# A change to a kernel

A Trainium2 kernel in Tile for eight cores. Each change is traced through the code before it is run; then its result is given, and at the end why.

## The inputs

From the reference program:

~~~python
kernel_name = 'mk_adaln_d1_jaxref_r8_7e01bd'
~~~

The reference program's inputs, by name, type and shape, before any split over the cores:

~~~text
L0_attn_x: bfloat16 [16, 256, 256]
L0_attn_w_qkv: bfloat16 [768, 256]
L0_attn_b_qkv: bfloat16 [768]
L0_attn_w_o: bfloat16 [256, 256]
L0_attn_b_o: bfloat16 [256]
L0_ffn_router_w: bfloat16 [8, 256]
L0_ffn_gate_w: bfloat16 [8, 512, 256]
L0_ffn_up_w: bfloat16 [8, 512, 256]
L0_ffn_down_w: bfloat16 [8, 256, 512]
L0_c: bfloat16 [16, 256]
L0_wmod: bfloat16 [256, 1536]
~~~

## The kernel

This version passes the check below.

~~~python
from concourse import mybir
from concourse.masks import make_identity, make_upper_triangular
BF = mybir.dt.bfloat16
F32 = mybir.dt.float32
I32 = mybir.dt.int32
ACT = mybir.ActivationFunctionType
ALU = mybir.AluOpType
X = mybir.AxisListType.X
P = 128
E = 8
EULER = 2.718281828459045
def input_shard_spec():
    rows = ("core_a", "core_b", "hbm")
    return {"L0_attn_x": (rows, None, None), "L0_c": (rows, None)}
def kernel(tc, ins, outs):
    nc = tc.nc
    V, S, G, T, SY = nc.vector, nc.scalar, nc.gpsimd, nc.tensor, nc.sync
    x, c = ins["L0_attn_x"], ins["L0_c"]
    wqkv, bqkv = ins["L0_attn_w_qkv"], ins["L0_attn_b_qkv"]
    wo, bo = ins["L0_attn_w_o"], ins["L0_attn_b_o"]
    rw, gw, uw, dw = (ins["L0_ffn_router_w"], ins["L0_ffn_gate_w"], ins["L0_ffn_up_w"], ins["L0_ffn_down_w"])
    wmod = ins["L0_wmod"]
    out = outs[0]
    with (
        tc.sbuf_pool(name="const", bufs=1) as cp,
        tc.sbuf_pool(name="work", bufs=2) as wp,
        tc.psum_pool(name="ps", bufs=2) as pp,
    ):
        def ps(tag, dt=F32):
            return pp.tile([P, 512 if dt == F32 else 1024], dt, name=f"ps{tag}" + ("" if dt == F32 else "h"), tag=tag, bufs=4 if tag == "A" else 2)
        x_sb = cp.tile([P, 4, 256], BF, name="x_sb")
        xv = x[:, :, :].rearrange("b (n p) d -> p (b n) d", p=P)
        SY.dma_start(out=x_sb[:, 0:2, :], in_=xv[:, 0:2, :])
        cT = cp.tile([P, 2, 2], BF, name="cT")
        for b in range(2):
            S.dma_start(out=cT[:, :, b], in_=c[b, :].rearrange("(k p) -> p k", p=P), allow_slow_non_contiguous=True)
        wT = cp.tile([P, 2, 768], BF, name="wT")
        SY.dma_start_transpose(out=wT[:], in_=wqkv[:, :])
        wm = [cp.tile([P, 2, 512], BF, name=f"wm{i}") for i in range(3)]
        wmv = wmod[:, :].rearrange("(k p) m -> p k m", p=P)
        S.dma_start(out=wm[0][:], in_=wmv[:, :, 0:512])
        S.dma_start(out=x_sb[:, 2:4, :], in_=xv[:, 2:4, :])
        qkb = cp.tile([P, 2, 4], F32, name="qkb")
        qkb0 = cp.tile([P, 2, 4], BF, name="qkb0")
        V.memset(qkb0[:], 0.0)
        bqk = bqkv[0:512].rearrange("(w t j r) -> j r w t", w=2, t=4, j=4)
        for j in range(4):
            G.dma_start(out=qkb0[32 * j : 32 * j + 16, :, :], in_=bqk[j], allow_slow_non_contiguous=True)
        wo_n = cp.tile([P, 2, 256], BF, name="wo_n")
        S.dma_start(out=wo_n[:], in_=wo[:, :].rearrange("(k p) d -> p k d", p=P))
        for i in range(1, 3):
            S.dma_start(out=wm[i][:], in_=wmv[:, :, 512 * i : 512 * i + 512])
        bo_c = cp.tile([P, 2], BF, name="bo_c")
        S.dma_start(out=bo_c[:], in_=bo[:].rearrange("(k p) -> p k", p=P), allow_slow_non_contiguous=True)
        bv_bc = cp.tile([P, 256], BF, name="bv_bc")
        S.dma_start(out=bv_bc[:], in_=bqkv[512:768].unsqueeze(0).to_broadcast([P, 256]))
        rw_n = cp.tile([8, 256], BF, name="rw_n")
        S.dma_start(out=rw_n[:], in_=rw[:, :])
        gT, uT, dT = [], [], []
        for e in range(E):
            for lst, nm, src, shp in ((gT, "g", gw, [P, 2, 512]), (uT, "u", uw, [P, 2, 512]), (dT, "d", dw, [P, 4, 256])):
                t = cp.tile(shp, BF, name=f"{nm}T{e}")
                SY.dma_start_transpose(out=t[:], in_=src[e])
                lst.append(t)
        wqk = cp.tile([P, 2, 2, 16, 32], BF, name="wqk")
        V.memset(wqk[:], 0.0)
        ident = cp.tile([P, P], BF, name="ident")
        make_identity(nc, ident[:])
        identf = cp.tile([P, P], F32, name="identf")
        V.tensor_copy(identf[:], ident[:])
        upper = cp.tile([P, P], BF, name="upper")
        make_upper_triangular(nc, upper[:])
        onesq = cp.tile([P, P], BF, name="onesq")
        V.memset(onesq[:], 1.0)
        io32 = cp.tile([P, P], I32, name="io32")
        G.iota(io32[:], [[1, P]], base=1, channel_multiplier=0)
        iota1 = cp.tile([P, P], BF, name="iota1")
        V.tensor_copy(iota1[:], io32[:])
        tri = cp.tile([P, 8, 8], F32, name="tri")
        V.memset(tri[:], 0.0)
        for e in range(1, 8):
            V.memset(tri[:, e, 0:e], 1.0)
        mhalf = cp.tile([P, 2], F32, name="mhalf")
        V.memset(mhalf[:], -0.5)
        eul = cp.tile([P, 16], F32, name="eul")
        V.memset(eul[:], EULER)
        vp = [cp.tile([P, 2, 16, 17], BF, name=f"vp{b}") for b in range(2)]
        for b in range(2):
            V.memset(vp[b][:, :, :, 16:17], 1.0)
        one16 = cp.tile([P, 1], F32, name="one16")
        V.tensor_reduce(one16[:], ident[:, 16:P:32], X, ALU.add)
        V.tensor_copy(qkb[:, 0], qkb0[:, 0])
        V.tensor_scalar(qkb[:, 1], qkb0[:, 1], one16[:], None, ALU.add)
        scf = cp.tile([P, 2, 2], F32, name="scf")
        sch = cp.tile([P, 2, 2], BF, name="sch")
        scl = cp.tile([P, 2, 2], BF, name="scl")
        S.activation(scf[:], cT[:], ACT.Silu)
        S.preload_act_table(ACT.Exp)
        V.tensor_copy(sch[:], scf[:])
        V.tensor_tensor(scl[:], scf[:], sch[:], ALU.subtract)
        parts = [(k, s) for k in range(2) for s in (sch, scl)]
        mods = []
        for i in range(3):
            pm = ps("C")
            for m in range(4):
                for n, (k, sc) in enumerate(parts):
                    T.matmul(pm[:, 2 * m : 2 * m + 2], lhsT=wm[i][:, k, 128 * m : 128 * m + 128], rhs=sc[:, k, :], start=n == 0, stop=n == 3)
            md = cp.tile([P, 2, 2, 2], F32, name=f"mod{i}")
            V.tensor_copy(md[:], pm[:, 0:8].rearrange("p (w k b) -> p w k b", w=2, k=2))
            mods.append(md)
        sa, ca, ga_r, sb, cb, gb_r = (mods[i][:, j] for i in range(3) for j in range(2))
        c1 = cp.tile([P, 2, 2, 2], F32, name="c1")
        V.tensor_scalar(c1[:, 0], ca, 1.0, None, ALU.add)
        V.tensor_scalar(c1[:, 1], cb, 1.0, None, ALU.add)
        sh = (sa, sb)
        gab = cp.tile([P, 2, 2, 2], F32, name="gab")
        gaa = cp.tile([P, 2, 2, 2], F32, name="gaa")
        gas = cp.tile([P, 2, 2, 2], F32, name="gas")
        for i, src in enumerate((ga_r, gb_r)):
            V.scalar_tensor_tensor(gaa[:, i], src, -1.0, src, ALU.mult, ALU.max)
            V.tensor_scalar(gas[:, i], src, 0.0, 2.0, ALU.is_ge, ALU.mult)
        V.tensor_scalar(gaa[:], gaa[:], 0.25, None, ALU.max)
        V.scalar_tensor_tensor(gab[:], gas[:], -1.0, gaa[:], ALU.add, ALU.mult)
        ga = gab[:, 0]
        rgc = cp.tile([P, 2, 2], F32, name="rgc")
        V.reciprocal(rgc[:], gab[:, 1])
        gb = cp.tile([P, 2, 256], F32, name="gb")
        rgb = cp.tile([P, 2, 256], F32, name="rgb")
        for dst, src in ((gb, gab[:, 1]), (rgb, rgc[:])):
            pg = ps("A")
            for b in range(2):
                for k in range(2):
                    o = 256 * b + 128 * k
                    T.matmul(pg[:, o : o + 128], lhsT=src[:, k, b : b + 1].to_broadcast([P, P]), rhs=identf[:], start=True, stop=True)
            S.copy(dst[:], pg[:].rearrange("p (b d) -> p b d", b=2))
        for w in range(2):
            for k in range(2):
                V.tensor_copy(wqk[:, w, k, :, 0:16], wT[:, k, 256 * w : 256 * w + 256].rearrange("p (h r) -> p h r", r=16))
        bo1 = cp.tile([P, 2, 256], F32, name="bo1")
        bos = cp.tile([P, 2], F32, name="bos")
        V.tensor_tensor(bo1[:], wo_n[:], bv_bc[:].unsqueeze(1).to_broadcast([P, 2, 256]), ALU.mult)
        V.tensor_reduce(bos[:], bo1[:], X, ALU.add)
        V.tensor_tensor(bos[:], bos[:], bo_c[:], ALU.add)
        bog = cp.tile([P, 2, 2], BF, name="bog")
        V.tensor_tensor(bog[:], ga, bos[:].unsqueeze(2).to_broadcast([P, 2, 2]), ALU.mult)
        woT = []
        for b in range(2):
            wog = wp.tile([P, 2, 256], BF, name="wog")
            for k in range(2):
                V.tensor_scalar(wog[:, k, :], wo_n[:, k, :], ga[:, k, b : b + 1], None, ALU.mult)
            w_ = cp.tile([P, 2, 256], BF, name=f"woT{b}")
            pt = ps("C", BF)
            for t in range(2):
                for k in range(2):
                    T.transpose(pt[:, 256 * t + 128 * k : 256 * t + 128 * k + 128], wog[:, k, 128 * t : 128 * t + 128], ident[:])
            S.copy(w_[:], pt[:, 0:512].rearrange("p (t e) -> p t e", t=2))
            woT.append(w_)
        rT = cp.tile([P, 2, 8], BF, name="rT")
        pr = ps("C", BF)
        for k in range(2):
            T.transpose(pr[:, 8 * k : 8 * k + 8], rw_n[:, 128 * k : 128 * k + 128], ident[0:8, 0:8])
        V.tensor_copy(rT[:], pr[:, 0:16].rearrange("p (k e) -> p k e", k=2))
        def layernorm(b, src, nm):
            st = wp.tile([P, 2, 6], F32, name="st")
            mv = wp.tile([P, 2, 2], F32, name="mv")
            rs = wp.tile([P, 2], F32, name="rs")
            hn = cp.tile([P, 2, 256], BF, name=f"hn{nm}{b}")
            for i in range(2):
                V.bn_stats(st[:, i, :], src[:, i, :])
                V.bn_aggr(mv[:, i, :], st[:, i, :])
            V.tensor_scalar(rs[:], mv[:, :, 1], 1e-5, None, ALU.add)
            G.tensor_tensor(rs[:], rs[:], mhalf[:], ALU.pow)
            for i in range(2):
                V.tensor_scalar(hn[:, i, :], src[:, i, :], mv[:, i, 0:1], rs[:, i : i + 1], ALU.subtract, ALU.mult)
            return hn
        def modulate(dst, src, which, k, b, eng):
            if eng == "act":
                S.activation(dst, src, ACT.Identity, bias=sh[which][:, k, b : b + 1], scale=c1[:, which, k, b : b + 1])
            else:
                V.tensor_scalar(dst, src, c1[:, which, k, b : b + 1], sh[which][:, k, b : b + 1], ALU.mult, ALU.add)
        def transpose_mod(b, hn, which, nm):
            pt = ps("C", BF)
            for k in range(2):
                for i in range(2):
                    T.transpose(pt[:, 256 * k + 128 * i : 256 * k + 128 * i + 128], hn[:, i, 128 * k : 128 * k + 128], ident[:])
            hT = cp.tile([P, 2, 256], BF, name=f"hT{nm}{b}")
            for k in range(2):
                modulate(hT[:, k, :], pt[:, 256 * k : 256 * k + 256], which, k, b, "act" if k == 0 else "dve")
            return hT
        def qkv(b, hT):
            q, k_ = (cp.tile([P, 4, 256], BF, name=f"qk{w}{b}") for w in range(2))
            for hf in range(2):
                for w, o in enumerate((q, k_)):
                    pq = ps("A")
                    for n in range(2):
                        t = 2 * hf + n
                        for k in range(2):
                            T.matmul(pq[:, 256 * n : 256 * n + 256], lhsT=wqk[:, w, k, 4 * t : 4 * t + 4, :], rhs=hT[:, k, :], start=k == 0, stop=k == 1)
                    if w == 0 or b == 1:
                        V.tensor_tensor(o[:, 2 * hf : 2 * hf + 2, :], pq[:].rearrange("p (t q) -> p t q", t=2), qkb[:, w, 2 * hf : 2 * hf + 2].unsqueeze(2).to_broadcast([P, 2, 256]), ALU.add)
                    else:
                        for n in range(2):
                            t = 2 * hf + n
                            S.activation(o[:, t, :], pq[:, 256 * n : 256 * n + 256], ACT.Identity, bias=qkb[:, w, t : t + 1])
            pv = ps("C")
            for i in range(2):
                for k in range(2):
                    T.matmul(pv[:, 256 * i : 256 * i + 256], lhsT=hT[:, k, 128 * i : 128 * i + 128], rhs=wT[:, k, 512:768], start=k == 0, stop=k == 1)
            V.tensor_copy(vp[b][:, :, :, 0:16], pv[:].rearrange("p (i h r) -> p i h r", i=2, r=16))
            return q, k_
        def attention(b, q, k_):
            pts = []
            for h in range(16):
                t, r = h // 4, slice(32 * (h % 4), 32 * (h % 4) + 32)
                sc = ps("A")
                for kt in range(2):
                    T.matmul(sc[:, 256 * kt : 256 * kt + 256], lhsT=k_[r, t, 128 * kt : 128 * kt + 128], rhs=q[r, t, :], start=True, stop=True)
                pT = cp.tile([P, 2, 256], BF, name=f"pT{h}", tag=f"pT{h}", bufs=2)
                S.activation(pT[:], sc[:].rearrange("p (k q) -> p k q", k=2), ACT.Exp, scale=0.25)
                pts.append(pT)
            o_n = cp.tile([P, 2, 16, 16], BF, name=f"on{b}")
            rc = cp.tile([P, 2, 16], F32, name=f"rc{b}")
            for i in range(2):
                po = ps("B")
                pov = po[:, 0:272].rearrange("p (h r) -> p h r", r=17)
                for h in range(16):
                    for kt in range(2):
                        T.matmul(pov[:, h, :], lhsT=pts[h][:, kt, 128 * i : 128 * i + 128], rhs=vp[b][:, kt, h, :], start=kt == 0, stop=kt == 1)
                V.reciprocal(rc[:, i, :], pov[:, :, 16])
                V.tensor_tensor(o_n[:, i], pov[:, :, 0:16], rc[:, i, :].unsqueeze(2).to_broadcast([P, 16, 16]), ALU.mult)
            return o_n, rc
        def attn_out(b, o_n):
            pt = ps("C", BF)
            for k in range(2):
                for i in range(2):
                    T.transpose(pt[:, 256 * k + 128 * i : 256 * k + 128 * i + 128], o_n[:, i, 8 * k : 8 * k + 8, :], ident[:])
            oT = cp.tile([P, 2, 256], BF, name=f"oT{b}")
            V.tensor_copy(oT[:], pt[:, 0:512].rearrange("p (k q) -> p k q", k=2))
            po = ps("C")
            for i in range(2):
                for k in range(2):
                    T.matmul(po[:, 256 * i : 256 * i + 256], lhsT=oT[:, k, 128 * i : 128 * i + 128], rhs=woT[b][:, k, :], start=k == 0, stop=False, skip_group_check=True)
                for k in range(2):
                    o = 256 * i + 128 * k
                    T.matmul(po[:, o : o + 128], lhsT=bog[:, k, b : b + 1].to_broadcast([P, P]), rhs=ident[:], start=False, stop=k == 1, skip_group_check=True)
            x1 = cp.tile([P, 2, 256], F32, name=f"x1{b}")
            V.tensor_tensor(x1[:], po[:].rearrange("p (i d) -> p i d", i=2), x_sb[:, 2 * b : 2 * b + 2, :], ALU.add)
            return x1
        def router(b, h2T):
            pl = ps("C")
            for i in range(2):
                for k in range(2):
                    T.matmul(pl[:, 8 * i : 8 * i + 8], lhsT=h2T[:, k, 128 * i : 128 * i + 128], rhs=rT[:, k, :], start=k == 0, stop=k == 1)
            lg = pl[:, 0:16].rearrange("p (i e) -> p i e", i=2)
            mx = wp.tile([P, 2], F32, name="mx")
            pe = wp.tile([P, 2, 8], F32, name="pe")
            z = wp.tile([P, 2], F32, name="z")
            z9 = wp.tile([P, 2], F32, name="z9")
            a = wp.tile([P, 2, 8, 8], F32, name="cmpa")
            q = wp.tile([P, 2, 8, 8], F32, name="cmpq")
            sx = wp.tile([P, 2, 8], F32, name="sx")
            mask = cp.tile([P, 2, 8], BF, name=f"mask{b}")
            w = cp.tile([P, 2, 8], F32, name=f"w{b}")
            V.tensor_reduce(mx[:], lg, X, ALU.max)
            V.tensor_tensor(pe[:], lg, mx[:].unsqueeze(2).to_broadcast([P, 2, 8]), ALU.subtract)
            G.tensor_tensor(pe[:].rearrange("p i e -> p (i e)"), eul[:], pe[:].rearrange("p i e -> p (i e)"), ALU.pow)
            pj = pe[:].unsqueeze(2).to_broadcast([P, 2, 8, 8])
            pi = pe[:].unsqueeze(3).to_broadcast([P, 2, 8, 8])
            V.tensor_tensor(q[:], pj, pi, ALU.is_equal)
            V.tensor_tensor(a[:], pj, pi, ALU.is_gt)
            V.tensor_tensor(q[:], q[:], tri[:].unsqueeze(1).to_broadcast([P, 2, 8, 8]), ALU.mult)
            V.tensor_reduce(z[:], pe[:], X, ALU.add)
            V.tensor_tensor(a[:], a[:], q[:], ALU.add)
            V.tensor_scalar(z9[:], z[:], 0.9, None, ALU.mult)
            V.tensor_tensor(a[:], a[:], pj, ALU.mult)
            V.reciprocal(z[:], z[:])
            V.tensor_reduce(sx[:], a[:], X, ALU.add)
            V.tensor_tensor(mask[:], sx[:], z9[:].unsqueeze(2).to_broadcast([P, 2, 8]), ALU.is_le)
            V.tensor_tensor(w[:], pe[:], z[:].unsqueeze(2).to_broadcast([P, 2, 8]), ALU.mult)
            V.tensor_tensor(w[:], w[:], mask[:], ALU.mult)
            return w, mask
        def dispatch(b, hn, w, mask):
            pc = ps("C")
            T.matmul(pc[:, 0:16], lhsT=upper[:], rhs=mask[:].rearrange("p i e -> p (i e)"), start=True, stop=False, skip_group_check=True)
            T.matmul(pc[:, 8:16], lhsT=onesq[:], rhs=mask[:, 0, :], start=False, stop=True, skip_group_check=True)
            pos = cp.tile([P, 2, 8], F32, name=f"pos{b}")
            V.tensor_tensor(pos[:], pc[:, 0:16].rearrange("p (i e) -> p i e", i=2), mask[:], ALU.mult)
            sel = cp.tile([P, 2, E, P], BF, name=f"sel{b}")
            hg = cp.tile([P, 2, E, P], BF, name=f"hg{b}")
            for e in range(E):
                for i in range(2):
                    V.tensor_scalar(sel[:, i, e, :], iota1[:], pos[:, i, e : e + 1], None, ALU.is_equal)
                if e % 4 == 3:
                    for k in range(2):
                        pg = ps("A")
                        for i in range(2):
                            T.matmul(pg[:], lhsT=hn[:, i, 128 * k : 128 * k + 128], rhs=sel[:, i, e - 3 : e + 1, :], start=i == 0, stop=i == 1)
                        modulate(hg[:, k, e - 3 : e + 1, :], pg[:].rearrange("p (e s) -> p e s", e=4), 1, k, b, "act" if k == 0 else "dve")
            whl = cp.tile([P, 2, 2, 8], BF, name=f"whl{b}")
            V.tensor_copy(whl[:, :, 0, :], w[:])
            V.tensor_tensor(whl[:, :, 1, :], w[:], whl[:, :, 0, :], ALU.subtract)
            pw = ps("C")
            for e in range(E):
                n = 0
                for i in range(2):
                    for hl in range(2):
                        T.matmul(pw[:, e : e + 1], lhsT=sel[:, i, e, :], rhs=whl[:, i, hl, e : e + 1], start=n == 0, stop=n == 3)
                        n += 1
            ws = cp.tile([P, E], F32, name=f"ws{b}")
            V.tensor_copy(ws[:], pw[:, 0:E])
            selT = cp.tile([P, E, 2, P], BF, name=f"selT{b}")
            for e2 in range(2):
                pt = ps("C", BF)
                for n in range(8):
                    e, i = 4 * e2 + n // 2, n % 2
                    T.transpose(pt[:, 128 * n : 128 * n + 128], sel[:, i, e, :], ident[:])
                V.tensor_copy(selT[:, 4 * e2 : 4 * e2 + 4], pt[:].rearrange("p (e i q) -> p e i q", e=4, i=2))
            return hg, ws, selT
        mine = cp.tile([P, 4, 256], BF, name="mine")
        def ffn(b, hg, ws, selT, x1):
            xg = cp.tile([P, 2, 256], F32, name=f"xg{b}")
            V.tensor_tensor(xg[:], x1[:], rgb[:, b, :].unsqueeze(1).to_broadcast([P, 2, 256]), ALU.mult)
            acc = ps("C")
            T.matmul(acc[:], lhsT=identf[:], rhs=xg[:].rearrange("p i d -> p (i d)"), start=True, stop=False, skip_group_check=True)
            for e in range(E):
                pgu = []
                for wt in (gT[e], uT[e]):
                    pg = ps("A")
                    for m in range(4):
                        for k in range(2):
                            T.matmul(pg[:, 128 * m : 128 * m + 128], lhsT=wt[:, k, 128 * m : 128 * m + 128], rhs=hg[:, k, e, :], start=k == 0, stop=k == 1)
                    pgu.append(pg)
                sg = wp.tile([P, 512], BF, name="sg", bufs=3)
                hh = wp.tile([P, 512], BF, name="hh", bufs=3)
                S.activation(sg[:], pgu[0][:], ACT.Silu)
                V.tensor_tensor(hh[:], sg[:], pgu[1][:], ALU.mult)
                po = ps("B")
                for m in range(4):
                    T.matmul(po[:, 0:256], lhsT=hh[:, 128 * m : 128 * m + 128], rhs=dT[e][:, m, :], start=m == 0, stop=m == 3)
                y = wp.tile([P, 256], BF, name="y", bufs=3)
                S.activation(y[:], po[:, 0:256], ACT.Identity, scale=ws[:, e : e + 1])
                for i in range(2):
                    T.matmul(acc[:, 256 * i : 256 * i + 256], lhsT=selT[:, e, i, :], rhs=y[:], start=False, stop=e == E - 1 and i == 1, skip_group_check=True)
            V.tensor_tensor(mine[:, 2 * b : 2 * b + 2, :], acc[:].rearrange("p (i d) -> p i d", i=2), gb[:, b, :].unsqueeze(1).to_broadcast([P, 2, 256]), ALU.mult)
        hT = []
        for b in range(2):
            hn = layernorm(b, x_sb[:, 2 * b : 2 * b + 2, :], "a")
            hT.append(transpose_mod(b, hn, 0, "a"))
        qk = [qkv(b, hT[b]) for b in range(2)]
        st = []
        for b in range(2):
            o_n, rc = attention(b, *qk[b])
            x1 = attn_out(b, o_n)
            hn = layernorm(b, x1, "f")
            h2T = transpose_mod(b, hn, 1, "f")
            w, mask = router(b, h2T)
            st.append((*dispatch(b, hn, w, mask), x1))
        for b in range(2):
            ffn(b, *st[b])
        every = cp.tile([P, 8, 1024], BF, name="every")
        with tc.collective(replica_groups=[list(range(8))], shared_outs=[every[:]], sems=1) as cc:
            (recv,) = cc.sems
            inc = cc.remote_dma_broadcast_einops(every[:], mine[:].rearrange("p n d -> p (n d)"), remote_sem=recv, repeat="R p f -> S p R f")
            cc.wait_inc(recv, inc, acquire=[every[:]])
        ov = out[:, :, :].rearrange("(r b) (n p) d -> p r (b n) d", r=8, p=P)
        for r in range(8):
            (SY if r % 2 == 0 else S).dma_start(out=ov[:, r], in_=every[:, r, :].rearrange("p (n d) -> p n d", n=4))
~~~

## The check

Each version is built for the chip and then run in the instruction-level simulator with its race detector on. The run must end, and the outputs must be finite and agree with the reference within bounds. A version can fail by a data race, a semaphore race, a deadlock, NaN or inf, wrong values, a read of memory that it has not written, or a refusal by the build. The simulator fills memory that was never written with NaN and refuses most reads of bytes that still belong to an earlier tile. Tile gives a tile its slot at its first write; tiles of one tag take their slots in the order in which the code first writes them, while other ready work may be reordered; a deadlock over slots is found when the kernel is built.

## Change 1, to the kernel above

~~~diff
--- before.py
+++ after.py
@@ -8,7 +8,6 @@
 X = mybir.AxisListType.X
 P = 128
 E = 8
-EULER = 2.718281828459045
 def input_shard_spec():
     rows = ("core_a", "core_b", "hbm")
     return {"L0_attn_x": (rows, None, None), "L0_c": (rows, None)}
@@ -27,7 +26,7 @@
         tc.psum_pool(name="ps", bufs=2) as pp,
     ):
         def ps(tag, dt=F32):
-            return pp.tile([P, 512 if dt == F32 else 1024], dt, name=f"ps{tag}" + ("" if dt == F32 else "h"), tag=tag, bufs=4 if tag == "A" else 2)
+            return pp.tile([P, 512 if dt == F32 else 1024], dt, name=f"ps{tag}" + ("" if dt == F32 else "h"), tag=tag, bufs={"A": 3, "B": 2, "C": 2, "D": 1}[tag])
         x_sb = cp.tile([P, 4, 256], BF, name="x_sb")
         xv = x[:, :, :].rearrange("b (n p) d -> p (b n) d", p=P)
         SY.dma_start(out=x_sb[:, 0:2, :], in_=xv[:, 0:2, :])
@@ -79,11 +78,9 @@
         tri = cp.tile([P, 8, 8], F32, name="tri")
         V.memset(tri[:], 0.0)
         for e in range(1, 8):
-            V.memset(tri[:, e, 0:e], 1.0)
+            V.memset(tri[:, e, 0:e], 1e-30)
         mhalf = cp.tile([P, 2], F32, name="mhalf")
         V.memset(mhalf[:], -0.5)
-        eul = cp.tile([P, 16], F32, name="eul")
-        V.memset(eul[:], EULER)
         vp = [cp.tile([P, 2, 16, 17], BF, name=f"vp{b}") for b in range(2)]
         for b in range(2):
             V.memset(vp[b][:, :, :, 16:17], 1.0)
@@ -124,15 +121,6 @@
         ga = gab[:, 0]
         rgc = cp.tile([P, 2, 2], F32, name="rgc")
         V.reciprocal(rgc[:], gab[:, 1])
-        gb = cp.tile([P, 2, 256], F32, name="gb")
-        rgb = cp.tile([P, 2, 256], F32, name="rgb")
-        for dst, src in ((gb, gab[:, 1]), (rgb, rgc[:])):
-            pg = ps("A")
-            for b in range(2):
-                for k in range(2):
-                    o = 256 * b + 128 * k
-                    T.matmul(pg[:, o : o + 128], lhsT=src[:, k, b : b + 1].to_broadcast([P, P]), rhs=identf[:], start=True, stop=True)
-            S.copy(dst[:], pg[:].rearrange("p (b d) -> p b d", b=2))
         for w in range(2):
             for k in range(2):
                 V.tensor_copy(wqk[:, w, k, :, 0:16], wT[:, k, 256 * w : 256 * w + 256].rearrange("p (h r) -> p h r", r=16))
@@ -160,145 +148,177 @@
         for k in range(2):
             T.transpose(pr[:, 8 * k : 8 * k + 8], rw_n[:, 128 * k : 128 * k + 128], ident[0:8, 0:8])
         V.tensor_copy(rT[:], pr[:, 0:16].rearrange("p (k e) -> p k e", k=2))
-        def layernorm(b, src, nm):
+        def rstd(mv, n, nm):
+            rs = wp.tile([P, n], F32, name=f"rs{nm}")
+            V.tensor_scalar(rs[:], mv[:, :, 1], 1e-5, None, ALU.add)
+            G.tensor_tensor(rs[:], rs[:], mhalf[:, 0:n], ALU.pow)
+            return rs
+        hT = cp.tile([P, 2, 2, 256], BF, name="hT")
+        def layer1(b):
             st = wp.tile([P, 2, 6], F32, name="st")
             mv = wp.tile([P, 2, 2], F32, name="mv")
-            rs = wp.tile([P, 2], F32, name="rs")
-            hn = cp.tile([P, 2, 256], BF, name=f"hn{nm}{b}")
-            for i in range(2):
-                V.bn_stats(st[:, i, :], src[:, i, :])
+            hn = wp.tile([P, 2, 256], BF, name="hn1")
+            for i in range(2):
+                V.bn_stats(st[:, i, :], x_sb[:, 2 * b + i, :])
                 V.bn_aggr(mv[:, i, :], st[:, i, :])
-            V.tensor_scalar(rs[:], mv[:, :, 1], 1e-5, None, ALU.add)
-            G.tensor_tensor(rs[:], rs[:], mhalf[:], ALU.pow)
-            for i in range(2):
-                V.tensor_scalar(hn[:, i, :], src[:, i, :], mv[:, i, 0:1], rs[:, i : i + 1], ALU.subtract, ALU.mult)
-            return hn
-        def modulate(dst, src, which, k, b, eng):
-            if eng == "act":
-                S.activation(dst, src, ACT.Identity, bias=sh[which][:, k, b : b + 1], scale=c1[:, which, k, b : b + 1])
-            else:
-                V.tensor_scalar(dst, src, c1[:, which, k, b : b + 1], sh[which][:, k, b : b + 1], ALU.mult, ALU.add)
-        def transpose_mod(b, hn, which, nm):
+            rs = rstd(mv, 2, "a")
+            for i in range(2):
+                V.tensor_scalar(hn[:, i, :], x_sb[:, 2 * b + i, :], mv[:, i, 0:1], rs[:, i : i + 1], ALU.subtract, ALU.mult)
             pt = ps("C", BF)
             for k in range(2):
                 for i in range(2):
                     T.transpose(pt[:, 256 * k + 128 * i : 256 * k + 128 * i + 128], hn[:, i, 128 * k : 128 * k + 128], ident[:])
-            hT = cp.tile([P, 2, 256], BF, name=f"hT{nm}{b}")
             for k in range(2):
-                modulate(hT[:, k, :], pt[:, 256 * k : 256 * k + 256], which, k, b, "act" if k == 0 else "dve")
-            return hT
-        def qkv(b, hT):
-            q, k_ = (cp.tile([P, 4, 256], BF, name=f"qk{w}{b}") for w in range(2))
-            for hf in range(2):
-                for w, o in enumerate((q, k_)):
-                    pq = ps("A")
-                    for n in range(2):
-                        t = 2 * hf + n
-                        for k in range(2):
-                            T.matmul(pq[:, 256 * n : 256 * n + 256], lhsT=wqk[:, w, k, 4 * t : 4 * t + 4, :], rhs=hT[:, k, :], start=k == 0, stop=k == 1)
-                    if w == 0 or b == 1:
-                        V.tensor_tensor(o[:, 2 * hf : 2 * hf + 2, :], pq[:].rearrange("p (t q) -> p t q", t=2), qkb[:, w, 2 * hf : 2 * hf + 2].unsqueeze(2).to_broadcast([P, 2, 256]), ALU.add)
-                    else:
-                        for n in range(2):
-                            t = 2 * hf + n
-                            S.activation(o[:, t, :], pq[:, 256 * n : 256 * n + 256], ACT.Identity, bias=qkb[:, w, t : t + 1])
+                src = pt[:, 256 * k : 256 * k + 256]
+                if k == 0:
+                    S.activation(hT[:, k, b, :], src, ACT.Identity, bias=sa[:, k, b : b + 1], scale=c1[:, 0, k, b : b + 1])
+                else:
+                    V.tensor_scalar(hT[:, k, b, :], src, c1[:, 0, k, b : b + 1], sa[:, k, b : b + 1], ALU.mult, ALU.add)
+        qT, kT = (cp.tile([P, 4, 2, 256], BF, name=f"qk{w}") for w in range(2))
+        def proj_qk(t):
+            for w, o in enumerate((qT, kT)):
+                pq = ps("C")
+                for k in range(2):
+                    T.matmul(pq[:], lhsT=wqk[:, w, k, 4 * t : 4 * t + 4, :], rhs=hT[:, k, :, :], start=k == 0, stop=k == 1)
+                dst, src = o[:, t], pq[:].rearrange("p (b q) -> p b q", b=2)
+                if w == 0 or t > 1:
+                    V.tensor_scalar(dst, src, qkb[:, w, t : t + 1], None, ALU.add)
+                else:
+                    S.activation(dst, src, ACT.Identity, bias=qkb[:, w, t : t + 1])
+        def proj_v(b):
             pv = ps("C")
             for i in range(2):
                 for k in range(2):
-                    T.matmul(pv[:, 256 * i : 256 * i + 256], lhsT=hT[:, k, 128 * i : 128 * i + 128], rhs=wT[:, k, 512:768], start=k == 0, stop=k == 1)
+                    T.matmul(pv[:, 256 * i : 256 * i + 256], lhsT=hT[:, k, b, 128 * i : 128 * i + 128], rhs=wT[:, k, 512:768], start=k == 0, stop=k == 1)
             V.tensor_copy(vp[b][:, :, :, 0:16], pv[:].rearrange("p (i h r) -> p i h r", i=2, r=16))
-            return q, k_
-        def attention(b, q, k_):
+        class Group:
+            pass
+        def attend(G_, q):
+            g = G_.g
+            po = [ps("B") for b in range(2)]
             pts = []
+            def weigh(h):
+                for b in range(2):
+                    for kt in range(2):
+                        T.matmul(po[b][:, 17 * h : 17 * h + 17], lhsT=pts[h][:, b, kt, :], rhs=vp[b][:, kt, h, :], start=kt == 0, stop=kt == 1, skip_group_check=True)
             for h in range(16):
                 t, r = h // 4, slice(32 * (h % 4), 32 * (h % 4) + 32)
                 sc = ps("A")
-                for kt in range(2):
-                    T.matmul(sc[:, 256 * kt : 256 * kt + 256], lhsT=k_[r, t, 128 * kt : 128 * kt + 128], rhs=q[r, t, :], start=True, stop=True)
-                pT = cp.tile([P, 2, 256], BF, name=f"pT{h}", tag=f"pT{h}", bufs=2)
-                S.activation(pT[:], sc[:].rearrange("p (k q) -> p k q", k=2), ACT.Exp, scale=0.25)
+                for b in range(2):
+                    for kt in range(2):
+                        T.matmul(sc[:, 256 * b + 128 * kt : 256 * b + 128 * kt + 128], lhsT=kT[r, t, b, 128 * kt : 128 * kt + 128], rhs=q[r, t, b, 128 * g : 128 * g + 128], start=True, stop=True)
+                pT = wp.tile([P, 2, 2, P], BF, name="pT", tag=f"pT{h}", bufs=2)
+                S.activation(pT[:], sc[:].rearrange("p (b k q) -> p b k q", b=2, k=2), ACT.Exp, scale=0.25)
                 pts.append(pT)
-            o_n = cp.tile([P, 2, 16, 16], BF, name=f"on{b}")
-            rc = cp.tile([P, 2, 16], F32, name=f"rc{b}")
-            for i in range(2):
-                po = ps("B")
-                pov = po[:, 0:272].rearrange("p (h r) -> p h r", r=17)
-                for h in range(16):
-                    for kt in range(2):
-                        T.matmul(pov[:, h, :], lhsT=pts[h][:, kt, 128 * i : 128 * i + 128], rhs=vp[b][:, kt, h, :], start=kt == 0, stop=kt == 1)
-                V.reciprocal(rc[:, i, :], pov[:, :, 16])
-                V.tensor_tensor(o_n[:, i], pov[:, :, 0:16], rc[:, i, :].unsqueeze(2).to_broadcast([P, 16, 16]), ALU.mult)
-            return o_n, rc
-        def attn_out(b, o_n):
+                if h >= 3:
+                    weigh(h - 3)
+                yield
+            for h in range(13, 16):
+                weigh(h)
+            G_.o = wp.tile([P, 2, 16, 16], BF, name="on")
+            G_.rc = cp.tile([P, 2, 16], F32, name=f"rc{g}")
+            for b in range(2):
+                pov = po[b][:, 0:272].rearrange("p (h r) -> p h r", r=17)
+                V.reciprocal(G_.rc[:, b, :], pov[:, :, 16])
+                V.tensor_tensor(G_.o[:, b], pov[:, :, 0:16], G_.rc[:, b, :].unsqueeze(2).to_broadcast([P, 16, 16]), ALU.mult)
+        def chain(G_):
+            g = G_.g
             pt = ps("C", BF)
-            for k in range(2):
-                for i in range(2):
-                    T.transpose(pt[:, 256 * k + 128 * i : 256 * k + 128 * i + 128], o_n[:, i, 8 * k : 8 * k + 8, :], ident[:])
-            oT = cp.tile([P, 2, 256], BF, name=f"oT{b}")
+            for i in range(2):
+                for k in range(2):
+                    T.transpose(pt[:, 256 * k + 128 * i : 256 * k + 128 * i + 128], G_.o[:, i, 8 * k : 8 * k + 8, :], ident[:])
+            oT = wp.tile([P, 2, 256], BF, name="oT")
             V.tensor_copy(oT[:], pt[:, 0:512].rearrange("p (k q) -> p k q", k=2))
+            yield
             po = ps("C")
             for i in range(2):
-                for k in range(2):
-                    T.matmul(po[:, 256 * i : 256 * i + 256], lhsT=oT[:, k, 128 * i : 128 * i + 128], rhs=woT[b][:, k, :], start=k == 0, stop=False, skip_group_check=True)
+                T.matmul(po[:, 256 * i : 256 * i + 256], lhsT=ident[:], rhs=x_sb[:, 2 * i + g, :], start=True, stop=False, skip_group_check=True)
                 for k in range(2):
                     o = 256 * i + 128 * k
-                    T.matmul(po[:, o : o + 128], lhsT=bog[:, k, b : b + 1].to_broadcast([P, P]), rhs=ident[:], start=False, stop=k == 1, skip_group_check=True)
-            x1 = cp.tile([P, 2, 256], F32, name=f"x1{b}")
-            V.tensor_tensor(x1[:], po[:].rearrange("p (i d) -> p i d", i=2), x_sb[:, 2 * b : 2 * b + 2, :], ALU.add)
-            return x1
-        def router(b, h2T):
+                    T.matmul(po[:, o : o + 128], lhsT=bog[:, k, i : i + 1].to_broadcast([P, P]), rhs=ident[:], start=False, stop=False, skip_group_check=True)
+                for k in range(2):
+                    T.matmul(po[:, 256 * i : 256 * i + 256], lhsT=oT[:, k, 128 * i : 128 * i + 128], rhs=woT[i][:, k, :], start=False, stop=k == 1, skip_group_check=True)
+            x1 = po[:].rearrange("p (i d) -> p i d", i=2)
+            yield
+            st = wp.tile([P, 2, 6], F32, name="st")
+            mv = wp.tile([P, 2, 2], F32, name="mv")
+            for i in range(2):
+                V.bn_stats(st[:, i, :], x1[:, i, :])
+                V.bn_aggr(mv[:, i, :], st[:, i, :])
+            rs = rstd(mv, 2, "f")
+            yield
+            hc = wp.tile([P, 2, 256], F32, name="hc")
+            G_.h2 = cp.tile([P, 2, 256], BF, name=f"h2{g}", bufs=1)
+            for i in range(2):
+                V.scalar_tensor_tensor(hc[:, i, :], x1[:, i, :], mv[:, i, 0:1], c1b[:, i, :], ALU.subtract, ALU.mult)
+            for i in range(2):
+                V.scalar_tensor_tensor(G_.h2[:, i, :], hc[:, i, :], rs[:, i : i + 1], sbb[:, i, :], ALU.mult, ALU.add)
+            yield
+            pt = ps("C", BF)
+            for i in range(2):
+                for k in range(2):
+                    T.transpose(pt[:, 256 * k + 128 * i : 256 * k + 128 * i + 128], G_.h2[:, i, 128 * k : 128 * k + 128], ident[:])
+            h2T = wp.tile([P, 2, 256], BF, name="h2T")
+            V.tensor_copy(h2T[:], pt[:, 0:512].rearrange("p (k q) -> p k q", k=2))
+            G_.xg = cp.tile([P, 2, 256], F32, name=f"xg{g}")
+            V.tensor_tensor(G_.xg[:], x1, rgb[:], ALU.mult)
             pl = ps("C")
             for i in range(2):
                 for k in range(2):
                     T.matmul(pl[:, 8 * i : 8 * i + 8], lhsT=h2T[:, k, 128 * i : 128 * i + 128], rhs=rT[:, k, :], start=k == 0, stop=k == 1)
+            yield
             lg = pl[:, 0:16].rearrange("p (i e) -> p i e", i=2)
             mx = wp.tile([P, 2], F32, name="mx")
             pe = wp.tile([P, 2, 8], F32, name="pe")
             z = wp.tile([P, 2], F32, name="z")
             z9 = wp.tile([P, 2], F32, name="z9")
-            a = wp.tile([P, 2, 8, 8], F32, name="cmpa")
             q = wp.tile([P, 2, 8, 8], F32, name="cmpq")
             sx = wp.tile([P, 2, 8], F32, name="sx")
-            mask = cp.tile([P, 2, 8], BF, name=f"mask{b}")
-            w = cp.tile([P, 2, 8], F32, name=f"w{b}")
+            G_.mask = cp.tile([P, 2, 8], BF, name=f"mask{g}")
+            G_.w = cp.tile([P, 2, 8], F32, name=f"w{g}")
             V.tensor_reduce(mx[:], lg, X, ALU.max)
             V.tensor_tensor(pe[:], lg, mx[:].unsqueeze(2).to_broadcast([P, 2, 8]), ALU.subtract)
-            G.tensor_tensor(pe[:].rearrange("p i e -> p (i e)"), eul[:], pe[:].rearrange("p i e -> p (i e)"), ALU.pow)
+            S.activation(pe[:], pe[:], ACT.Exp)
             pj = pe[:].unsqueeze(2).to_broadcast([P, 2, 8, 8])
             pi = pe[:].unsqueeze(3).to_broadcast([P, 2, 8, 8])
-            V.tensor_tensor(q[:], pj, pi, ALU.is_equal)
-            V.tensor_tensor(a[:], pj, pi, ALU.is_gt)
-            V.tensor_tensor(q[:], q[:], tri[:].unsqueeze(1).to_broadcast([P, 2, 8, 8]), ALU.mult)
+            V.tensor_tensor(q[:], pj, pi, ALU.subtract)
+            V.tensor_tensor(q[:], q[:], tri[:].unsqueeze(1).to_broadcast([P, 2, 8, 8]), ALU.add)
+            V.scalar_tensor_tensor(q[:], q[:], 0.0, pj, ALU.is_gt, ALU.mult)
+            V.tensor_reduce(sx[:], q[:], X, ALU.add)
             V.tensor_reduce(z[:], pe[:], X, ALU.add)
-            V.tensor_tensor(a[:], a[:], q[:], ALU.add)
             V.tensor_scalar(z9[:], z[:], 0.9, None, ALU.mult)
-            V.tensor_tensor(a[:], a[:], pj, ALU.mult)
+            V.tensor_tensor(G_.mask[:], sx[:], z9[:].unsqueeze(2).to_broadcast([P, 2, 8]), ALU.is_le)
+            yield
+            pc = ps("C")
+            T.matmul(pc[:, 0:16], lhsT=upper[:], rhs=G_.mask[:].rearrange("p i e -> p (i e)"), start=True, stop=False, skip_group_check=True)
+            T.matmul(pc[:, 8:16], lhsT=onesq[:], rhs=G_.mask[:, 0, :], start=False, stop=True, skip_group_check=True)
+            G_.pos = cp.tile([P, 2, 8], F32, name=f"pos{g}")
+            V.tensor_tensor(G_.pos[:], pc[:, 0:16].rearrange("p (i e) -> p i e", i=2), G_.mask[:], ALU.mult)
             V.reciprocal(z[:], z[:])
-            V.tensor_reduce(sx[:], a[:], X, ALU.add)
-            V.tensor_tensor(mask[:], sx[:], z9[:].unsqueeze(2).to_broadcast([P, 2, 8]), ALU.is_le)
-            V.tensor_tensor(w[:], pe[:], z[:].unsqueeze(2).to_broadcast([P, 2, 8]), ALU.mult)
-            V.tensor_tensor(w[:], w[:], mask[:], ALU.mult)
-            return w, mask
-        def dispatch(b, hn, w, mask):
-            pc = ps("C")
-            T.matmul(pc[:, 0:16], lhsT=upper[:], rhs=mask[:].rearrange("p i e -> p (i e)"), start=True, stop=False, skip_group_check=True)
-            T.matmul(pc[:, 8:16], lhsT=onesq[:], rhs=mask[:, 0, :], start=False, stop=True, skip_group_check=True)
-            pos = cp.tile([P, 2, 8], F32, name=f"pos{b}")
-            V.tensor_tensor(pos[:], pc[:, 0:16].rearrange("p (i e) -> p i e", i=2), mask[:], ALU.mult)
-            sel = cp.tile([P, 2, E, P], BF, name=f"sel{b}")
-            hg = cp.tile([P, 2, E, P], BF, name=f"hg{b}")
+            V.tensor_tensor(G_.w[:], pe[:], z[:].unsqueeze(2).to_broadcast([P, 2, 8]), ALU.mult)
+            V.tensor_tensor(G_.w[:], G_.w[:], G_.mask[:], ALU.mult)
+            yield
+        def dispatch(G_):
+            g = G_.g
+            sel = wp.tile([P, 2, E, P], BF, name="sel")
+            G_.hg = cp.tile([P, 2, E, P], BF, name=f"hg{g}")
             for e in range(E):
                 for i in range(2):
-                    V.tensor_scalar(sel[:, i, e, :], iota1[:], pos[:, i, e : e + 1], None, ALU.is_equal)
+                    V.tensor_scalar(sel[:, i, e, :], iota1[:], G_.pos[:, i, e : e + 1], None, ALU.is_equal)
                 if e % 4 == 3:
                     for k in range(2):
                         pg = ps("A")
                         for i in range(2):
-                            T.matmul(pg[:], lhsT=hn[:, i, 128 * k : 128 * k + 128], rhs=sel[:, i, e - 3 : e + 1, :], start=i == 0, stop=i == 1)
-                        modulate(hg[:, k, e - 3 : e + 1, :], pg[:].rearrange("p (e s) -> p e s", e=4), 1, k, b, "act" if k == 0 else "dve")
-            whl = cp.tile([P, 2, 2, 8], BF, name=f"whl{b}")
-            V.tensor_copy(whl[:, :, 0, :], w[:])
-            V.tensor_tensor(whl[:, :, 1, :], w[:], whl[:, :, 0, :], ALU.subtract)
+                            T.matmul(pg[:], lhsT=G_.h2[:, i, 128 * k : 128 * k + 128], rhs=sel[:, i, e - 3 : e + 1, :], start=i == 0, stop=i == 1)
+                        dst, src = G_.hg[:, k, e - 3 : e + 1, :], pg[:].rearrange("p (e s) -> p e s", e=4)
+                        if k == 0:
+                            S.copy(dst, src)
+                        else:
+                            V.tensor_copy(dst, src)
+                    yield
+            whl = wp.tile([P, 2, 2, 8], BF, name="whl")
+            V.tensor_copy(whl[:, :, 0, :], G_.w[:])
+            V.tensor_tensor(whl[:, :, 1, :], G_.w[:], whl[:, :, 0, :], ALU.subtract)
             pw = ps("C")
             for e in range(E):
                 n = 0
@@ -306,62 +326,99 @@
                     for hl in range(2):
                         T.matmul(pw[:, e : e + 1], lhsT=sel[:, i, e, :], rhs=whl[:, i, hl, e : e + 1], start=n == 0, stop=n == 3)
                         n += 1
-            ws = cp.tile([P, E], F32, name=f"ws{b}")
-            V.tensor_copy(ws[:], pw[:, 0:E])
-            selT = cp.tile([P, E, 2, P], BF, name=f"selT{b}")
+            G_.ws = cp.tile([P, E], F32, name=f"ws{g}")
+            V.tensor_copy(G_.ws[:], pw[:, 0:E])
+            yield
+            G_.selT = cp.tile([P, E, 2, P], BF, name=f"selT{g}")
             for e2 in range(2):
                 pt = ps("C", BF)
                 for n in range(8):
                     e, i = 4 * e2 + n // 2, n % 2
                     T.transpose(pt[:, 128 * n : 128 * n + 128], sel[:, i, e, :], ident[:])
-                V.tensor_copy(selT[:, 4 * e2 : 4 * e2 + 4], pt[:].rearrange("p (e i q) -> p e i q", e=4, i=2))
-            return hg, ws, selT
-        mine = cp.tile([P, 4, 256], BF, name="mine")
-        def ffn(b, hg, ws, selT, x1):
-            xg = cp.tile([P, 2, 256], F32, name=f"xg{b}")
-            V.tensor_tensor(xg[:], x1[:], rgb[:, b, :].unsqueeze(1).to_broadcast([P, 2, 256]), ALU.mult)
-            acc = ps("C")
-            T.matmul(acc[:], lhsT=identf[:], rhs=xg[:].rearrange("p i d -> p (i d)"), start=True, stop=False, skip_group_check=True)
-            for e in range(E):
+                V.tensor_copy(G_.selT[:, 4 * e2 : 4 * e2 + 4], pt[:].rearrange("p (e i q) -> p e i q", e=4, i=2))
+                yield
+        def ffn(G_):
+            acc = ps("D")
+            T.matmul(acc[:], lhsT=identf[:], rhs=G_.xg[:].rearrange("p i d -> p (i d)"), start=True, stop=False, skip_group_check=True)
+            hs = [None] * E
+            def up(e):
                 pgu = []
                 for wt in (gT[e], uT[e]):
                     pg = ps("A")
                     for m in range(4):
                         for k in range(2):
-                            T.matmul(pg[:, 128 * m : 128 * m + 128], lhsT=wt[:, k, 128 * m : 128 * m + 128], rhs=hg[:, k, e, :], start=k == 0, stop=k == 1)
+                            T.matmul(pg[:, 128 * m : 128 * m + 128], lhsT=wt[:, k, 128 * m : 128 * m + 128], rhs=G_.hg[:, k, e, :], start=k == 0, stop=k == 1)
                     pgu.append(pg)
                 sg = wp.tile([P, 512], BF, name="sg", bufs=3)
-                hh = wp.tile([P, 512], BF, name="hh", bufs=3)
+                hs[e] = wp.tile([P, 512], BF, name="hh", bufs=3)
                 S.activation(sg[:], pgu[0][:], ACT.Silu)
-                V.tensor_tensor(hh[:], sg[:], pgu[1][:], ALU.mult)
+                V.tensor_tensor(hs[e][:], sg[:], pgu[1][:], ALU.mult)
+            def down(e):
                 po = ps("B")
                 for m in range(4):
-                    T.matmul(po[:, 0:256], lhsT=hh[:, 128 * m : 128 * m + 128], rhs=dT[e][:, m, :], start=m == 0, stop=m == 3)
+                    T.matmul(po[:, 0:256], lhsT=hs[e][:, 128 * m : 128 * m + 128], rhs=dT[e][:, m, :], start=m == 0, stop=m == 3)
                 y = wp.tile([P, 256], BF, name="y", bufs=3)
-                S.activation(y[:], po[:, 0:256], ACT.Identity, scale=ws[:, e : e + 1])
+                S.activation(y[:], po[:, 0:256], ACT.Identity, scale=G_.ws[:, e : e + 1])
                 for i in range(2):
-                    T.matmul(acc[:, 256 * i : 256 * i + 256], lhsT=selT[:, e, i, :], rhs=y[:], start=False, stop=e == E - 1 and i == 1, skip_group_check=True)
-            V.tensor_tensor(mine[:, 2 * b : 2 * b + 2, :], acc[:].rearrange("p (i d) -> p i d", i=2), gb[:, b, :].unsqueeze(1).to_broadcast([P, 2, 256]), ALU.mult)
-        hT = []
+                    T.matmul(acc[:, 256 * i : 256 * i + 256], lhsT=G_.selT[:, e, i, :], rhs=y[:], start=False, stop=e == E - 1 and i == 1, skip_group_check=True)
+            for e in range(E):
+                up(e)
+                if e >= 1:
+                    down(e - 1)
+                yield
+            down(E - 1)
+            G_.out = cp.tile([P, 2, 256], BF, name=f"mine{G_.g}")
+            V.tensor_tensor(G_.out[:], acc[:].rearrange("p (i d) -> p i d", i=2), gbb[:], ALU.mult)
+        def run(*gens):
+            live = list(gens)
+            while live:
+                for it in list(live):
+                    if next(it, live) is live:
+                        live.remove(it)
+        def seq(*gens):
+            for it in gens:
+                yield from it
+        groups = [Group(), Group()]
+        for g, G_ in enumerate(groups):
+            G_.g = g
         for b in range(2):
-            hn = layernorm(b, x_sb[:, 2 * b : 2 * b + 2, :], "a")
-            hT.append(transpose_mod(b, hn, 0, "a"))
-        qk = [qkv(b, hT[b]) for b in range(2)]
-        st = []
-        for b in range(2):
-            o_n, rc = attention(b, *qk[b])
-            x1 = attn_out(b, o_n)
-            hn = layernorm(b, x1, "f")
-            h2T = transpose_mod(b, hn, 1, "f")
-            w, mask = router(b, h2T)
-            st.append((*dispatch(b, hn, w, mask), x1))
-        for b in range(2):
-            ffn(b, *st[b])
-        every = cp.tile([P, 8, 1024], BF, name="every")
-        with tc.collective(replica_groups=[list(range(8))], shared_outs=[every[:]], sems=1) as cc:
-            (recv,) = cc.sems
-            inc = cc.remote_dma_broadcast_einops(every[:], mine[:].rearrange("p n d -> p (n d)"), remote_sem=recv, repeat="R p f -> S p R f")
-            cc.wait_inc(recv, inc, acquire=[every[:]])
-        ov = out[:, :, :].rearrange("(r b) (n p) d -> p r (b n) d", r=8, p=P)
-        for r in range(8):
-            (SY if r % 2 == 0 else S).dma_start(out=ov[:, r], in_=every[:, r, :].rearrange("p (n d) -> p n d", n=4))
+            layer1(b)
+        def setup():
+            proj_qk(0)
+            yield
+            proj_qk(1)
+            yield
+            yield
+            proj_v(0)
+            yield
+            proj_v(1)
+            yield
+            proj_qk(2)
+            yield
+            yield
+            proj_qk(3)
+            yield
+        run(setup(), attend(groups[0], qT))
+        rows_of = {}
+        for nm, src in (("c1b", c1[:, 1]), ("sbb", sb), ("rgb", rgc[:]), ("gbb", gab[:, 1])):
+            dst = cp.tile([P, 2, 256], F32, name=nm)
+            pg = ps("C")
+            for b in range(2):
+                for k in range(2):
+                    o = 256 * b + 128 * k
+                    T.matmul(pg[:, o : o + 128], lhsT=src[:, k, b : b + 1].to_broadcast([P, P]), rhs=identf[:], start=True, stop=True)
+            V.tensor_copy(dst[:], pg[:].rearrange("p (b d) -> p b d", b=2))
+            rows_of[nm] = dst
+        c1b, sbb, rgb, gbb = (rows_of[nm] for nm in ("c1b", "sbb", "rgb", "gbb"))
+        run(seq(chain(groups[0]), dispatch(groups[0])), attend(groups[1], qT))
+        run(seq(chain(groups[1]), dispatch(groups[1])), ffn(groups[0]))
+        run(ffn(groups[1]))
+        ov = out[:, :, :].rearrange("(r b) (g p) d -> g p r b d", r=8, p=P)
+        for g, G_ in enumerate(groups):
+            every = cp.tile([P, 8, 512], BF, name=f"every{g}")
+            with tc.collective(replica_groups=[list(range(8))], shared_outs=[every[:]], sems=1) as cc:
+                (recv,) = cc.sems
+                inc = cc.remote_dma_broadcast_einops(every[:], G_.out[:].rearrange("p n d -> p (n d)"), remote_sem=recv, repeat="R p f -> S p R f")
+                cc.wait_inc(recv, inc, acquire=[every[:]])
+            for r in range(8):
+                (SY if r % 2 == 0 else S).dma_start(out=ov[g, :, r], in_=every[:, r, :].rearrange("p (n d) -> p n d", n=2))
~~~

### Trace

1. The hunks in order.
 - `EULER` and `eul` are dropped. `ps` now gives tag A 3 slots, B 2, C 2 and D 1. The ones in `tri` become 1e-30.
 - The tag-A setup of `gb`/`rgb` is removed; `c1b, sbb, rgb, gbb` come later through tag C.
 - `layernorm`, `transpose_mod` and `qkv` become `layer1`, `proj_qk(t)` and `proj_v(b)`, with `hT`, `qT`, `kT` covering both batches.
 - `attention` becomes the generator `attend`, with query groups `g`, two B tiles held throughout, and `weigh` lagging by 3 heads.
 - `attn_out`, the second norm and the router become `chain`; `dispatch` and `ffn` become generators, `acc` moving to tag D.
 - `run`/`seq`/`setup` interleave the generators. One collective becomes two, on `every0` and `every1`, 512 columns each.

2. PSUM total: 3 + 2 + 2 + 1 = 8 slots of one 2 KiB bank each (512 F32 or 1024 BF). The Trainium skill's PSUM page gives 8 banks per partition, so the pool fits exactly.

3. Can the slots of tag C deadlock in `chain`? First writes go: `pt` for `oT`, `po`, `pt` for `h2T`, `pl`, `pc`. `po` (as `x1`) lives until `V.tensor_tensor(G_.xg[:], x1, rgb[:], ALU.mult)`, which precedes `pl`. While `po` holds one slot, the `h2T` transposes take the slot that the `oT` copy freed. `pl` then takes whichever of the two frees. No holder waits on a later tile of the tag.

4. Tags A, B and D. `attend` holds both B slots from `weigh(0)` to its last normalising reads; the next B tiles are the other group's, later `down`'s, all later in the code. `up` needs two A slots of three and a `dispatch` tile one; a `dispatch` tile's inputs come from `chain`, never from a later `ffn` tile. `acc` of group 1 waits for the `gbb` multiply of group 0, emitted earlier. No cycle appears.

5. Accumulation bits in `po[b]`: each head writes columns 17h to 17h+16, with `start=kt == 0` and the second matmul next for that bank. A later head's start clears only bits, and the earlier pair is already complete, so its data stays. In `chain`, the second row block's `start=True` at `i=1` likewise follows the finished `i=0` group.

6. Operand legality. `scalar_tensor_tensor(hc..., x1[:, i, :], mv..., c1b...)` has one PSUM tensor input, and the `xg` multiply has one as well. GpSimd runs only `rstd`'s pow, on SBUF. `rhs=hT[:, k, :, :]` is 512 columns, one bank of F32. Nothing here is refused.

7. Tie rule with `tri` at 1e-30: q = pj − pi + tri, then is_gt 0. For equal values 1e-30 > 0 gives 1 where tri is set and 0 otherwise; for exponentials of ordinary size, a nonzero difference dwarfs 1e-30. The router order survives.

8. Who writes each moved name before its read? `c1b`, `sbb`, `rgb` and `gbb` are made after the first `run` and before any `chain`, so those hold. The first `run` is `run(setup(), attend(groups[0], qT))`, and its loop advances `setup` once, then `attend` once, per round. By hand:
 - Round 1: `proj_qk(0)`; then h=0.
 - Round 2: `proj_qk(1)`; then h=1.
 - Round 3: resumption reaches the second bare `yield`, nothing emitted; then h=2.
 - Round 4: `proj_v(0)`; then h=3.
 - Round 5: `proj_v(1)`; then h=4.
 - Round 6: `proj_qk(2)`; round 7 nothing; round 8 `proj_qk(3)`.

9. Are the score operands in time? h=4 needs t=1 in round 5, written in round 2. h=8 needs t=2 in round 9, written in round 6. h=12 needs t=3 in round 13, written in round 8. All in time.

10. Are the values in time? In round 4, h=3 satisfies `if h >= 3`, so `weigh(h - 3)` is `weigh(0)`. That loops `for b in range(2)` and reads `rhs=vp[b][:, kt, h, :]`, 17 columns. For b=0, `proj_v(0)` wrote columns 0:16 in that same round. For b=1, the only earlier write is `V.memset(vp[b][:, :, :, 16:17], 1.0)`, which covers column 16. Columns 0:16 of `vp[1]` are written by `V.tensor_copy(vp[b][:, :, :, 0:16], ...)` inside `proj_v(1)`, emitted in round 5.

11. Could Tile move the round-5 copy ahead? Dependencies follow the order of the code, so the copy is a write after the round-4 read and must wait for it. The matmuls for b=1, h=0, kt=0 and 1 therefore stream 16 columns of `vp[1]` that nothing has written, on every schedule. `vp[1]` is a `const` tile with its own storage, and its slot exists since the memset. Round 5's `weigh(1)` follows `proj_v(1)`, so head 0 of batch 1, group 0 is the only victim.

12. What follows: the simulator's fill of those bytes is NaN, and the matmul reads them as its `rhs`. The unwritten read is the first event.

13. Remaining places: `G_.h2`, `G_.xg`, `G_.pos` and `G_.w` are written in `chain` before `seq` starts `dispatch`. `hs[e]` is written by `up(e)` one step before `down(e)`, with 3 slots. The two collectives use separate `every` tiles and separate semaphores. None of these competes with step 10.

14. Weighing: slots, banks, operand rules and router arithmetic give no earlier failure. The read of `vp[1]` before its writer is certain on every schedule. The forecast is a failure by a read of never-written memory, with NaN as the other form it could be reported in.

Verdict before the run: it reads memory that it has not written, or goes out of bounds (chance of passing: 3 in 100).

### Result

The version was refused by the build.

~~~text
AssertionError: scalar_tensor_tensor: in1 lowers to [[16, 128], [8, 2], [0, 8], [1, 8]], which has 3 free dimensions of more than one element; the compiler back end takes at most two besides the partition dimension (contiguous dimensions merge: slice or rearrange the operand so that they do, or issue one scalar_tensor_tensor per outer index) (the compiler back end: "ScalarTensorTensor instruction requires 2D or 3D inputs")
~~~

## Trying a fix

The message names `in1` of a `scalar_tensor_tensor`: 128 partitions, then counts 2, 8, 8 with steps 8, 0, 1. That is `pj`, the `pe` view `unsqueeze(2).to_broadcast([P, 2, 8, 8])`. The zero step keeps its dimensions from merging, so three free dimensions remain where two are allowed. The changed line `V.scalar_tensor_tensor(q[:], q[:], 0.0, pj, ALU.is_gt, ALU.mult)` set it off; the old kernel gave `pj` only to `tensor_tensor`. One instruction per batch row `i` leaves `in1` with [0, 8], [1, 8] and keeps the fused compare and multiply. The other printed `scalar_tensor_tensor` calls have operands that merge to at most two free dimensions. Separately, step 10's fault stands behind the refusal: `weigh(0)` reads `vp[1]` in round 4, `proj_v(1)` follows in round 5. Removing the first bare `yield` moves `proj_v(1)` to round 4, ahead of `weigh(0)`.

~~~diff
--- before.py
+++ after.py
@@ -284,5 +284,6 @@
             V.tensor_tensor(q[:], pj, pi, ALU.subtract)
             V.tensor_tensor(q[:], q[:], tri[:].unsqueeze(1).to_broadcast([P, 2, 8, 8]), ALU.add)
-            V.scalar_tensor_tensor(q[:], q[:], 0.0, pj, ALU.is_gt, ALU.mult)
+            for i in range(2):
+                V.scalar_tensor_tensor(q[:, i], q[:, i], 0.0, pe[:, i, :].unsqueeze(1).to_broadcast([P, 8, 8]), ALU.is_gt, ALU.mult)
             V.tensor_reduce(sx[:], q[:], X, ALU.add)
             V.tensor_reduce(z[:], pe[:], X, ALU.add)
@@ -389,5 +390,4 @@
             proj_qk(1)
             yield
-            yield
             proj_v(0)
             yield
~~~

Each `in1` now has two free dimensions, and both halves of `q` are written before the reduction into `sx`. `proj_v(0)` falls in round 3, `proj_v(1)` in round 4, `proj_qk(2)` in round 5 and `proj_qk(3)` in round 7, all before their readers; no tile or slot is added. The remaining risk is numerical: the activation `Exp` near the 0.9 threshold, and regrouped tokens that might exceed 128 positions per expert. A further refusal hidden by this one is also possible. Chance of passing: 73 in 100.

The patched version passed the check.

The pass confirms that the build takes the two calls with their split operand, and that no unwritten read, race or wrong value is found with `proj_v(1)` in round 4. The patch cures the refusal. It gives up one fused instruction over both `i`, now two, and one idle round of `setup`, and nothing else of the change. Neither hunk was tested alone, so the run does not prove that the removed `yield` was needed. The patched version was not run on a chip.

## Why change 1 failed

The rule comes from the build's message: besides the partition dimension, a `scalar_tensor_tensor` operand may keep at most two dimensions of more than one element once contiguous ones merge. Before the change `pj` went only to `tensor_tensor`, which takes the same view both there and in the patched version, so the limit as met here concerns this instruction.

The second fault, which no run showed, rests on the check's own rule: bytes never written are filled with NaN and reading them fails. Tile orders a write behind a read that stands before it in the code, so `proj_v(1)` had to be emitted before `weigh(0)`. Before the change `qkv` for both batches came ahead of any `attention`.

On a chip. The build refuses this version, so no program exists and nothing reaches a chip.

The trace in hindsight. Step 6 went wrong. It checked the `scalar_tensor_tensor` on `hc` for PSUM inputs and concluded "Nothing here is refused." It never visited the one in the router. Its clause that GpSimd runs only the `pow` also leaves out `G.iota` and the `G.dma_start` calls, which do not touch PSUM either. Step 7 read that line, but only for its arithmetic. Legality was assumed from memory space and bank size, without forming the access pattern; writing out the strides of `pj` shows the third dimension.

The fault that steps 10 to 12 named stands in the printed order, but what it would do was not run: the build stopped first, and the patched version mends both faults at once. Step 14 repeated step 6's error when it said that operand rules give no earlier failure, since a build refusal precedes any read.

To carry over. When a change gives a `scalar_tensor_tensor` a broadcast or strided operand, write out its step and count pairs, merge the contiguous ones, and count the free dimensions left against the instruction's limit of two.
